# A change to a kernel

A Trainium2 kernel in Tile for eight cores. Each change is traced through the code before it is run; then its result is given, and at the end why.

## The inputs

From the reference program:

~~~python
kernel_name = 'mk_cond_seq_d2_seqx_r4_20015c'
~~~

The reference program's inputs, by name, type and shape, before any split over the cores:

~~~text
x: bfloat16 [8, 512, 288]
cond_1152: bfloat16 [8, 288]
L0_cond_P: bfloat16 [288, 64]
L0_cond_W: bfloat16 [2016, 288]
L0_cond_b: bfloat16 [2016]
L1_cond_w_adaln: bfloat16 [288, 1728]
L1_cond_b_adaln: bfloat16 [1728]
L1_cond_w_qkv: bfloat16 [288, 864]
L1_cond_b_qkv: bfloat16 [864]
L1_cond_w_proj: bfloat16 [288, 288]
L1_cond_b_proj: bfloat16 [288]
L1_cond_w_gate: bfloat16 [288, 4]
L1_cond_w1: bfloat16 [4, 288, 1152]
L1_cond_b1: bfloat16 [4, 1152]
L1_cond_w2: bfloat16 [4, 1152, 288]
L1_cond_b2: bfloat16 [4, 288]
~~~

## The kernel

This version passes the check below. Parts that the changes do not touch are left out, as marked.

~~~python
import numpy as np
from concourse import mybir
import concourse.bass as bass
F = mybir.dt.float32
BF = mybir.dt.bfloat16
H = mybir.dt.float16
I32 = mybir.dt.int32
A = mybir.AluOpType
AF = mybir.ActivationFunctionType
AX = mybir.AxisListType
PSUM = bass.MemoryType.PSUM
C8 = ("core_a", "core_b", "hbm")
# ... lines 13 to 29 left out
def kernel(tc, ins, outs):
    nc = tc.nc
    V, S, T, G, SY = nc.vector, nc.scalar, nc.tensor, nc.gpsimd, nc.sync
# ... lines 33 to 39 left out
    with tc.tile_pool(name="res", bufs=1) as res, tc.tile_pool(name="wk", bufs=2) as wk:
# ... lines 41 to 79 left out
        SY.dma_start(out=wgate[:], in_=ins["L1_cond_w_gate"][0:256, :].rearrange("(k p) n -> p k n", p=128))
        wgr = res.tile([32, 4], BF, name="wgr")
        SY.dma_start(out=wgr[:], in_=ins["L1_cond_w_gate"][256:288, :])
        b1_r = fr.tile([36, 128], BF, name="b1_r")
        SY.dma_start(out=b1_r[:], in_=ins["L1_cond_b1"][:, :].rearrange("e (m p) -> (e m) p", p=128))
        b2_sb = res.tile([4, 288], BF, name="b2_sb")
        SY.dma_start(out=b2_sb[:], in_=ins["L1_cond_b2"][:, :])
        w1_sb = res.tile([128, 2, 4, 1152], BF, name="w1_sb")
        w1r = res.tile([128, 4, 1152], BF, name="w1r")
        w2_sb = res.tile([128, 36, 288], BF, name="w2_sb")
        idf = cst[0:64, 0:64]
        cmask = cst[0:64, 64:128]
        idm3 = cst[0:64, 128:192]
        mU = cst[0:64, 192:256]
        mL = cst[0:64, 256:320]
        id24 = cst[0:64, 320:384]
        nhalf = res.tile([128, 4], F, name="nhalf")
        V.memset(nhalf[:], -0.5)
        ones1 = res.tile([1, 128], BF, name="ones1")
        V.memset(ones1[:], 1.0)
        twos1 = fr.tile([1, 8], BF, name="twos1")
        V.memset(twos1[:], 2.0)
        identh = res.tile([128, 128], H, name="identh")
        V.tensor_copy(identh[:], identb[:])
        wqk = res.tile([128, 3, 2, 16, 32], BF, name="wqk")
        va = res.tile([128, 4, 16, 20], H, name="va")
        x_rot = res.tile([128, 4, 288], F, name="x_rot")
        hT = res.tile([128, 3, 512], H, name="hT")
        q_sb = res.tile([128, 4, 512], H, name="q_sb")
        k_sb = res.tile([128, 4, 512], H, name="k_sb")
        on = res.tile([128, 4, 288], H, name="on")
        x1 = res.tile([128, 4, 288], F, name="x1")
        modc = res.tile([128, 12], F, name="modc")
        b1c = res.tile([128, 36], F, name="b1c")
        zcol = res.tile([128, 1], F, name="zcol")
        V.memset(zcol[:], 0.0)
        gmsa = res.tile([128, 288], F, name="gmsa")
# ... lines 117 to 122 stand in the diff
        ones_f = res.tile([128, 1], F, name="ones_f")
        V.memset(ones_f[:], 1.0)
        sO = res.tile([97, 3], H, name="sO")
        V.memset(sO[96:97, :], 1.0)
        bvT = res.tile([97, 3], H, name="bvT")
        V.memset(bvT[96:97, :], 1.0)
# ... lines 129 to 141 stand in the diff
                    for k in range(3):
                        kk = 97 if k == 2 else 96
                        if stage == 0 or m < 2:
                            mm(mc[0:w, ci:ci + 1], lhsT=wada[0:kk, k, col:col + w], rhs=R["sO"][0:kk, k:k + 1],
                               start=(k == 0), stop=(k == 2))
                        else:
# ... lines 148 to 154 stand in the diff
                S.activation(modc[0:96, 3:6], mc[0:96, 3:6], AF.Identity, bias=ones_f[0:96, 0:1])
            else:
                V.tensor_copy(modc[:, 6:9], mc[:, 0:3])
                V.tensor_scalar(out=modc[:, 9:12], in0=mc[:, 3:6], scalar1=1.0, scalar2=None, op0=A.add)
        def proj_bias(psp, tag, **kw):
            bw_ps = psp.tile([128, 288], F, name="bw_ps", tag=tag, **kw)[96:97, :]
            for k in range(3):
                kk = 97 if k == 0 else 96
                mm(bw_ps, lhsT=R["bvT"][0:kk, k:k + 1], rhs=wproj[0:kk, k, :], start=(k == 0), stop=(k == 2))
            V.tensor_tensor(out=wpg[96:97, 0, :], in0=bw_ps, in1=gmsa[96:97, :], op=A.mult)
        def row_stats(pool):
            st = pool.tile([128, 4, 6], F, name="st", bufs=1)
            mv = pool.tile([128, 4, 2], F, name="mv", bufs=1)
            rs = pool.tile([128, 4], F, name="rs", bufs=1)
            mean = pool.tile([128, 4], F, name="mean", bufs=1)
            for c in range(4):
                V.bn_stats(out=st[:, c, :], in_=x_rot[:, c, :])
                V.bn_aggr(out=mv[:, c, :], in_=st[:, c, :])
            V.tensor_copy(mean[:], mv[:, :, 0])
            V.tensor_scalar(out=rs[:], in0=mv[:, :, 1], scalar1=1e-6, scalar2=None, op0=A.add)
            G.tensor_tensor(out=rs[:], in0=rs[:], in1=nhalf[:], op=A.pow)
            return mean, rs
        def layernorm1(pool, psp, tags, mean, rs):
            nb = pool.tile([128, 4], F, name="nb", bufs=1)
            xh = pool.tile([128, 4, 288], H, name="xh", bufs=1)
            V.scalar_tensor_tensor(out=nb[:], in0=mean[:], scalar=-1.0, in1=rs[:], op0=A.mult, op1=A.mult)
            for b in range(2):
                c0, c1 = 2 * b, 2 * b + 1
                V.tensor_scalar(out=xh[:, c0, :], in0=x_rot[:, c0, :], scalar1=mean[:, c0:c0 + 1], scalar2=rs[:, c0:c0 + 1],
                                op0=A.subtract, op1=A.mult)
                S.activation(xh[:, c1, :], x_rot[:, c1, :], AF.Identity, scale=rs[:, c1:c1 + 1], bias=nb[:, c1:c1 + 1])
            for b in range(2):
                tp = psp.tile([96, 3, 256], H, name=f"tp{b}", tag=tags[b])
                for c in range(2):
                    for k in range(3):
# ... lines 190 to 196 stand in the diff
                                        scalar2=modc[0:96, k:k + 1], op0=A.mult, op1=A.add)
        with tc.tile_pool(name="p1", bufs=2) as p1, \
             tc.tile_pool(name="ps1", bufs=1, space=PSUM) as ps1:
            def stt(out, in0, sc_, in1, op1=A.add):
                V.scalar_tensor_tensor(out=out, in0=in0, scalar=sc_, in1=in1, op0=A.mult, op1=op1)
            plan = []
            seq = [0]
            def at(t, fn):
                plan.append((t, seq[0], fn))
                seq[0] += 1
            def silu2(rows, src_t, nm):
                th = p1.tile([rows, 288], F, name=nm + "th", bufs=1)
                S.activation(th[:], src_t[:], AF.Tanh, scale=0.5)
                o = p1.tile([rows, 288], H, name=nm + "o", bufs=1)
                V.scalar_tensor_tensor(out=o[:], in0=th[:], scalar=1.0, in1=src_t[:], op0=A.add, op1=A.mult)
                return o
            def v_a():
                R["sc"] = silu2(8, cond_sb, "sc")
            def v_b():
                wt_ps = ps1.tile([96, 3, 256], BF, name="wt_ps", tag="mi")
                for k in range(3):
                    for t in range(2):
                        T.transpose(out=wt_ps[:, k, 126 * t:126 * t + 126], in_=W_sb[:, t, 96 * k:96 * k + 96],
                                    identity=identb[0:126, 0:126])
                WT = p1.tile([96, 3, 252], BF, name="WT", bufs=1)
                S.copy(WT[:], wt_ps[:, :, 0:252])
                sct_ps = ps1.tile([96, 3, 8], H, name="sct_ps", tag="mi2")
                for k in range(3):
                    T.transpose(out=sct_ps[:, k, :], in_=R["sc"][:, 96 * k:96 * k + 96], identity=identh[0:8, 0:8])
                scT = p1.tile([96, 3, 8], H, name="scT", bufs=1)
                V.tensor_copy(scT[:], sct_ps[:])
                R["WT"], R["scT"] = WT, scT
            def v_c():
                v_ps = ps1.tile([8, 252], F, name="v_ps", tag="mi")
                for k in range(3):
                    mm(v_ps[:], lhsT=R["scT"][:, k, :], rhs=R["WT"][:, k, :], start=(k == 0), stop=False)
# ... lines 233 to 236 left out
            def v_d():
# ... lines 238 to 243 left out
                G.indirect_dma_start(out=Au[:, 1:64], out_offset=None,
# ... lines 245 to 248 left out
                for k in range(3):
                    G.tensor_copy(wqk[0:96, k, :, :, 0:18], wqkv[0:96, k, 0:576].rearrange("p (t h d) -> p t h d", t=2, h=16))
            def p_early():
                G.memset(wqk[:], 0.0)
            def p_late():
                G.memset(va[:], 1.0)
                G.memset(hT[96:128, :, :], 0.0)
                G.memset(wqkv[96:128, :, :], 0.0)
                G.memset(wpg[96:128, :, :], 0.0)
# ... lines 258 to 263 left out
            def n_gram():
                g_ps = ps1.tile([64, 64], F, name="g_ps", tag="ch")
# ... lines 266 to 274 left out
                G.tensor_tensor(out=dsc[:], in0=dg[:], in1=nhalf[0:64, 0:1], op=A.pow)
                R["G"], R["dsc"] = G_sb, dsc
            def n_pt():
                pt_ps = ps1.tile([64, 288], BF, name="pt_ps", tag="mi2")
# ... lines 279 to 285 left out
                G.tensor_copy(R["PTh"][:], PT[:, 0:64])
                R["PT"] = PT
            def n_init():
# ... lines 289 to 291 left out
                gd_ps = ps1.tile([64, 64], F, name="gd_ps", tag="ch")
                mm(gd_ps[:], lhsT=R["G"][:], rhs=X[:], start=True, stop=True)
# ... lines 294 to 298 left out
            def n_h1():
                t_ps = ps1.tile([64, 64], F, name="t_ps", tag="ch")
# ... lines 301 to 303 left out
                m_ps = ps1.tile([64, 64], F, name="m_ps", tag="ch2")
                mm(m_ps[:], lhsT=idf, rhs=idm3, start=True, stop=False)
                R["T"], R["mps"] = T_sb, m_ps
            def n_h2(half=False):
                def f():
                    Cm, m_ps = R["C"], R["mps"]
                    mm(m_ps[:], lhsT=Cm[:], rhs=R["T"][:], start=False, stop=True)
                    x_ps = ps1.tile([64, 64], F, name="x_ps", tag="xp")
# ... lines 312 to 325 left out
            def w_early_a():
                xt_ps = ps1.tile([64, 64], F, name="waxt", tag="mi2")
# ... lines 328 to 330 left out
            def w_early_b():
                w_ps = ps1.tile([64, 128], F, name="waw", tag="mi2")
# ... lines 333 to 336 left out
            def n_xt(nm):
                def f():
                    xt_ps = ps1.tile([64, 64], F, name=nm + "xt", tag="xp")
# ... lines 340 to 344 left out
            def n_w(nm, full):
                def f():
                    XT, PT = R[nm], R["PT"]
                    w_ps = ps1.tile([64, 128], F, name=nm + "w", tag="xp")
# ... lines 349 to 361 left out
            def x_t(k):
                def f():
                    if k == 0:
                        R["xT"] = p1.tile([96, 3, 512], BF, name="xT", bufs=1)
                    xt = ps1.tile([96, 512], BF, name="xt", tag="mi")
                    for c in range(4):
                        T.transpose(out=xt[:, 128 * c:128 * c + 128], in_=x_sb[:, c, 96 * k:96 * k + 96], identity=identb[:])
                    S.copy(R["xT"][:, k, :], xt[:])
                return f
            def x_stats(c):
                def f():
                    if c == 0:
                        R["st0"] = p1.tile([128, 4, 6], F, name="st0", bufs=1)
                        R["mv0"] = p1.tile([128, 4, 2], F, name="mv0", bufs=1)
                        R["m2"] = p1.tile([128, 4], F, name="m2x", bufs=1)
                        R["var0"] = p1.tile([128, 4], F, name="var0", bufs=1)
                    V.bn_stats(out=R["st0"][:, c, :], in_=x_sb[:, c, :])
                    V.bn_aggr(out=R["mv0"][:, c, :], in_=R["st0"][:, c, :])
                    if c == 3:
                        G.tensor_tensor(out=R["m2"][:], in0=R["mv0"][:, :, 0], in1=R["mv0"][:, :, 0], op=A.add)
                        G.tensor_scalar(out=R["var0"][:], in0=R["mv0"][:, :, 1], scalar1=1e-6, scalar2=None, op0=A.add)
                return f
            HS = 0.95
            t = 16.3
            for it in range(NEWTON - 1):
                if it == 2:
                    at(t - 0.1, w_early_a)
                    at(t + 0.45, w_early_b)
                at(t, n_h1)
                at(t + 0.01, x_stats(it))
                at(t + HS, n_h2(it == 1))
                if it < 3:
                    at(t + HS + 0.05, x_t(it))
                t += 2 * HS
            def n_check():
                d_ = p1.tile([64, 64], F, name="mchk", bufs=1)
                G.tensor_tensor(out=d_[:], in0=R["M"][:], in1=idm3, op=A.subtract)
                G.tensor_tensor(out=d_[:], in0=d_[:], in1=idf, op=A.subtract)
                G.tensor_tensor(out=d_[:], in0=d_[:], in1=d_[:], op=A.mult)
                R["mchk"] = d_
            def n_check2():
                mx_ = p1.tile([64, 1], F, name="mchx", bufs=1)
# ... lines 404 to 409 stand in the diff
            state = {}
            def start_w(key):
                state["n"] = state.get("n", 0) + 1
                tag = "sw" if state["n"] % 2 else ("ch2" if key == "wah" else "xp")
                s_ps = ps1.tile([64, 128], F, name="s_ps", tag=tag)
                if key == "WW":
                    mm(s_ps[:], lhsT=idf, rhs=R["WW"][:], start=True, stop=False)
                else:
                    mm(s_ps[:], lhsT=identh[0:64, 0:64], rhs=R[key][:], start=True, stop=False)
                state["s_ps"] = s_ps
            def sweep(key, lowout, last=False, ahead=None):
                def f():
                    if not state:
                        src = R[key]
                    else:
                        if "s_ps" not in state:
                            start_w(key)
                        s_ps = state.pop("s_ps")
                        Ln, Un = state["L"], state["U"]
                        mm(s_ps[:, 0:64], lhsT=Ln[:], rhs=Un[:], start=False, stop=False)
                        mm(s_ps[:, 64:128], lhsT=Un[:], rhs=Ln[:], start=False, stop=True)
                        if ahead:
                            start_w(ahead)
                        src = s_ps
                    v_ = p1.tile([64, 1], F, name="v_", tag="v_", bufs=3)
                    jk = p1.tile([64, 64], F, name="junk2", tag="junk")
                    V.tensor_tensor_reduce(out=jk[:], in0=src[:, 0:64], in1=idf, op0=A.mult, op1=A.add,
                                           scale=0.5, scalar=-0.5, accum_out=v_[:])
                    state["vp"], state["v"] = state.get("v"), v_
                    if last:
                        return
                    dt = H if lowout else F
                    Un = p1.tile([64, 64], dt, name="Un", tag="Un" + str(lowout))
                    V.tensor_tensor(out=Un[:], in0=src[:, 0:64], in1=mU, op=A.mult)
                    hp = p1.tile([64, 1], F, name="hp", tag="hp")
                    V.tensor_scalar(out=hp[:], in0=v_[:], scalar1=-0.5, scalar2=v_[:, 0:1], op0=A.is_ge, op1=A.add)
# ... lines 446 to 449 left out
                    state["L"], state["U"] = Ln, Un
# ... lines 451 to 462 left out
            def e_a():
# ... lines 464 to 466 left out
                G.tensor_copy(w1_sb[0:1, 0, :, 0:1], Au[0:1, 1:5].rearrange("p (e o) -> p e o", o=1))
                G.tensor_copy(w1r[:, 0, 0:1], zcol[:])
                G.tensor_copy(w2_sb[0:1, 0:36:9, 0:1], Au[0:1, 1:5].rearrange("p (e o) -> p e o", o=1))
# ... lines 470 to 475 left out
                at_ps = ps1.tile([64, 64], F, name="at_ps", tag="ex")
# ... lines 477 to 479 left out
                V.tensor_tensor(out=B[:], in0=Am[:], in1=at_ps[:], op=A.subtract)
                V.tensor_tensor(out=nB[:], in0=at_ps[:], in1=Am[:], op=A.subtract)
                R["B"], R["nB"] = B, nB
            def e_b():
                B, nB = R["B"], R["nB"]
                B2 = p1.tile([64, 64], F, name="B2", bufs=1)
                e_ps = ps1.tile([64, 128], F, name="e_ps0", tag="ex")
# ... lines 487 to 489 left out
            def e_c():
                B, B2 = R["B"], R["B2"]
                e_ps = ps1.tile([64, 128], F, name="e_ps1", tag="ex")
# ... lines 493 to 507 left out
                G.tensor_tensor(out=q1[:], in0=B2q[:], in1=id24, op=A.add)
                G.tensor_tensor(out=e0[:], in0=B2e[:], in1=idf, op=A.add)
                G.tensor_tensor(out=o0[:], in0=B3o[:], in1=B[:], op=A.add)
                G.tensor_tensor(out=LL[:, 0:64], in0=e0[:], in1=o0[:], op=A.add)
                G.tensor_tensor(out=LL[:, 64:128], in0=e0[:], in1=o0[:], op=A.subtract)
# ... lines 513 to 524 left out
            def e_d2():
                e_ps = ps1.tile([64, 128], F, name="e_ps2", tag="ex")
# ... lines 527 to 530 left out
            def e_q(last):
                def f():
                    RR = R["RR"]
                    e_ps = ps1.tile([64, 128], F, name="e_ps3", tag="ex")
                    if not last:
                        mm(e_ps[:, 0:64], lhsT=RR[:, 64:128], rhs=RR[:, 0:64], start=True, stop=True)
                    mm(e_ps[:, 64:128], lhsT=RR[:, 0:64], rhs=RR[:, 64:128], start=True, stop=True)
                    if last:
                        FT = res.tile([64, 64], F, name="FT")
                        V.tensor_tensor(out=FT[:], in0=e_ps[:, 64:128], in1=idf, op=A.subtract)
                        R["FT"] = FT
                    else:
                        RRn = p1.tile([64, 128], F, name="RRn", tag="RR")
                        S.copy(RRn[:], e_ps[:])
                        R["RR"] = RRn
                return f
            at(22.96, e_a)
            at(24.25, e_b)
            at(24.4, e_c)
            at(25.95, e_d1)
            at(27.52, e_d2)
            te = 29.12
            for q in range(SQ):
                at(te, e_q(q == SQ - 1))
                te += SWEEP
            def a_so():
                S.activation(sO[0:96, :].unsqueeze(2), R["scT"][:, :, bass.ds(pid, 1)], AF.Copy, scale=0.5)
                sOb = p1.tile([97, 3, 128], H, name="sOb", bufs=1)
                S.copy(sOb[:], sO[:].unsqueeze(2).to_broadcast([97, 3, 128]))
                R["sO"], R["sOb"] = sO, sOb
            def a_bt():
                bc_ps = ps1.tile([128, 8], BF, name="bc_ps", tag="mi2")
                T.transpose(out=bc_ps[:, 0:4], in_=bq_r[:].rearrange("g j d -> g (j d)"), identity=identb[0:4, 0:4])
                T.transpose(out=bc_ps[:, 4:8], in_=bk_r[:].rearrange("g j d -> g (j d)"), identity=identb[0:4, 0:4])
                S.activation(bcol[:, 0:4], bc_ps[:, 0:4], AF.Copy, scale=hd)
                S.copy(bcol[:, 4:8], bc_ps[:, 4:8])
            def a_b1():
                b1_ps = ps1.tile([128, 36], BF, name="b1_ps", tag="mi2")
                T.transpose(out=b1_ps[:], in_=b1_r[:], identity=identb[0:36, 0:36])
                S.copy(b1c[:], b1_ps[:])
            def a_bv():
                bv_ps = ps1.tile([96, 4], F, name="bv_ps", tag="mi2")
                for k in range(3):
# ... lines 574 to 581 stand in the diff
                        R["gp"] = ps1.tile([128, 288], F, name="gp", tag="mc")
                    gp = R["gp"]
                    kk = 97 if k == 2 else 96
                    mm(gp[:], lhsT=R["sOb"][0:kk, k, :], rhs=wada[0:kk, k, 288 * v6:288 * v6 + 288], start=(k == 0), stop=(k == 2))
                    if k == 2:
                        S.copy(gt[:], gp[:])
                return f
            at(14.9, a_so)
            tg = 0.0
            for v6, gt, ts_ in ((2, gmsa, (17.0, 18.9, 20.8, 21.5)), (5, gmlp, (24.45, 29.16, 32.36, 35.56))):
                for k in range(3):
                    at(ts_[k], a_g(v6, gt, k))
            at(24.42, a_bt)
            at(25.99, a_b1)
            at(29.2, a_bv)
            def x_y(k):
                def f():
                    if k == 0:
                        R["yps"] = ps1.tile([64, 512], F, name="y_ps", tag="ch")
                    mm(R["yps"][:], lhsT=P_sb[:, k, :], rhs=R["xT"][:, k, :], start=(k == 0), stop=(k == 2))
                    if k == 2:
                        R["Y0"] = res.tile([64, 512], H, name="Y0")
                        S.copy(R["Y0"][:], R["yps"][:])
                return f
            def x_z():
                X5b = p1.tile([64, 64], H, name="X5b", bufs=1)
                S.copy(X5b[:], R["wb"][:])
                z_ps = ps1.tile([64, 512], F, name="z_ps", tag="mi2")
                mm(z_ps[:], lhsT=X5b[:], rhs=R["Y0"][:], start=True, stop=True)
                zT = p1.tile([64, 512], H, name="zT", bufs=1)
                S.copy(zT[:], z_ps[:])
                R["zT"] = zT
            def x_u(hh):
                def f():
                    if hh == 0:
                        R["UT"] = p1.tile([64, 289], H, name="UT", bufs=1)
                    n = 144 + hh
                    ut_ps = ps1.tile([64, 145], F, name="ut_ps", tag="ch2")
                    mm(ut_ps[:, 0:n], lhsT=R["wb"][:], rhs=R["PT"][:, 144 * hh:144 * hh + n], start=True, stop=True)
                    S.copy(R["UT"][:, 144 * hh:144 * hh + n], ut_ps[:, 0:n])
# ... lines 622 to 628 stand in the diff
                def f():
                    r_ps = ps1.tile([128, 288], F, name="r_ps", tag=("ch", "ch2", "mi", "mi2")[c])
                    mm(r_ps[:], lhsT=identb[:], rhs=x_sb[:, c, :], start=True, stop=False)
# ... lines 632 to 638 stand in the diff
                V.tensor_scalar(out=sg0[:], in0=state["v"][:], scalar1=-0.5, scalar2=-2.0, op0=A.is_ge, op1=A.mult)
                FTs = p1.tile([64, 64], H, name="FTs", bufs=1)
                stt(FTs[:], R["FT"][:], sg0[:, 0:1], R["FT"][:])
# ... lines 642 to 648 stand in the diff
                for c in range(4):
                    mm(dm[:, c:c + 1], lhsT=R["zT"][:, 128 * c:128 * c + 128], rhs=FV[:, 288:289], start=True, stop=True)
                for c in range(4):
                    mm(R["rps"][c][:], lhsT=R["zT"][:, 128 * c:128 * c + 128], rhs=FV[:, 0:288], start=False, stop=True)
                    S.copy(x_rot[:, c, :], R["rps"][c][:])
                t_ = p1.tile([128, 4], F, name="t_", bufs=1)
                mean = p1.tile([128, 4], F, name="mean", bufs=1)
                rs = p1.tile([128, 4], F, name="rs", bufs=1)
                V.tensor_tensor(out=t_[:], in0=dm[:], in1=R["m2"][:], op=A.add)
                V.tensor_tensor(out=t_[:], in0=dm[:], in1=t_[:], op=A.mult)
                V.tensor_tensor(out=rs[:], in0=R["var0"][:], in1=t_[:], op=A.subtract)
# ... lines 660 to 677 stand in the diff
                for _, _, fn in sorted(plan, key=lambda p: (p[0], p[1])):
                    fn()
        def exact_rotation(pf, psf):
            big = 1e15
            Wm = pf.tile([64, 128], F, name="Wm")
            Uf = pf.tile([64, 64], F, name="Uf")
            Lf = pf.tile([64, 64], F, name="Lf")
            tm = pf.tile([64, 64], F, name="tm")
            vf = pf.tile([64, 1], F, name="vf")
            hf = pf.tile([64, 1], F, name="hf")
            rf = pf.tile([64, 1], F, name="rf")
            def clamp(out, in_):
                V.tensor_scalar(out=out, in0=in_, scalar1=big, scalar2=-big, op0=A.min, op1=A.max)
            def sweeps(shift):
                V.memset(Uf[:], 0.0)
                V.memset(Lf[:], 0.0)
                with tc.For_i(0, 66, 1):
                    s_ps = psf.tile([64, 128], F, name="sf")
                    mm(s_ps[:], lhsT=idf, rhs=Wm[:], start=True, stop=False)
                    mm(s_ps[:, 0:64], lhsT=Lf[:], rhs=Uf[:], start=False, stop=False)
                    mm(s_ps[:, 64:128], lhsT=Uf[:], rhs=Lf[:], start=False, stop=True)
                    V.tensor_tensor_reduce(out=tm[:], in0=s_ps[:, 0:64], in1=idf, op0=A.mult, op1=A.add,
                                           scale=0.5, scalar=(-0.5 if shift else 0.0), accum_out=vf[:])
                    if shift:
                        V.tensor_scalar(out=hf[:], in0=vf[:], scalar1=-0.5, scalar2=vf[:, 0:1], op0=A.is_ge, op1=A.add)
                    else:
                        V.tensor_copy(hf[:], vf[:])
                    V.reciprocal(rf[:], hf[:])
                    clamp(rf[:], rf[:])
                    clamp(Uf[:], s_ps[:, 0:64])
                    V.tensor_tensor(out=Uf[:], in0=Uf[:], in1=mU, op=A.mult)
                    V.tensor_scalar(out=Lf[:], in0=s_ps[:, 64:128], scalar1=rf[:, 0:1], scalar2=None, op0=A.mult)
                    clamp(Lf[:], Lf[:])
                    V.tensor_tensor(out=Lf[:], in0=Lf[:], in1=mL, op=A.mult)
            V.tensor_copy(Wm[:, 0:64], R["G"][:])
            V.tensor_copy(Wm[:, 64:128], R["G"][:])
# ... lines 714 to 716 left out
            G.tensor_tensor(out=dsf[:], in0=dsf[:], in1=nhalf[0:64, 0:1], op=A.pow)
# ... lines 718 to 765 left out
        PO = {"m": dict(offset=0), "n": dict(offset=14336)}
        def k_proj(g, hT, psp, tag, bufs, h=None):
            t0, n = (0, 512) if h is None else (256 * h, 256)
            kp = psp.tile([128, 512], F, name="kp", tag=tag, bufs=bufs, **PO.get(tag, {}))[:, 0:n]
            for k in range(3):
                mm(kp, lhsT=wqk[:, k, 1, 4 * g:4 * g + 4, :].rearrange("p j d -> p (j d)"), rhs=hT[:, k, t0:t0 + n],
                   start=(k == 0), stop=(k == 2))
            V.tensor_scalar(out=k_sb[:, g, t0:t0 + n], in0=kp, scalar1=bcol[:, 4 + g:5 + g], scalar2=None, op0=A.add)
        def q_proj(g, h, psp, tag, bufs, on_act=False):
            qp = psp.tile([128, 256], F, name="qp", tag=tag, bufs=bufs, **PO.get(tag, {}))
            for k in range(3):
                mm(qp[:], lhsT=wqk[:, k, 0, 4 * g:4 * g + 4, :].rearrange("p j d -> p (j d)"), rhs=hT[:, k, 256 * h:256 * h + 256],
                   start=(k == 0), stop=(k == 2))
            dst = q_sb[:, g, 256 * h:256 * h + 256]
            if on_act:
                S.activation(dst, qp[:], AF.Identity, scale=hd, bias=bcol[:, g:g + 1])
            else:
                V.tensor_scalar(out=dst, in0=qp[:], scalar1=hd, scalar2=bcol[:, g:g + 1], op0=A.mult, op1=A.add)
        def v_proj(c, psp, tag, bufs):
            vp = psp.tile([128, 288], F, name="vp", tag=tag, bufs=bufs, **PO.get(tag, {}))
            for k in range(3):
                mm(vp[:], lhsT=hT[:, k, 128 * c:128 * c + 128], rhs=wqkv[:, k, 576:864], start=(k == 0), stop=(k == 2))
            V.tensor_copy(va[:, c, :, 0:18], vp[:].rearrange("p (h d) -> p h d", h=16))
# ... lines 789 to 801 left out
        G.memset(oT[96:128, :, :], 0.0)
        G.memset(oT[96:97, 0, :], 1.0)
        def proj_a(h, psp, tag, bufs):
            tp = psp.tile([96, 3, 256], H, name="tpo", tag=tag, bufs=bufs, **PO.get(tag, {}))
# ... lines 806 to 809 left out
        def proj_b(h, c, psp, tag, bufs):
            pp = psp.tile([128, 288], F, name="pp", tag=tag, bufs=bufs, **PO.get(tag, {}))
# ... lines 812 to 825 left out
        def ln2_a(h):
# ... lines 827 to 831 left out
            G.tensor_tensor(out=rs2[:, b:b + 2], in0=rs2[:, b:b + 2], in1=nhalf[:, 0:2], op=A.pow)
            for c in (b, b + 1):
                V.tensor_scalar(out=xh2[:, c, :], in0=x1[:, c, :], scalar1=mv2[:, c, 0:1], scalar2=rs2[:, c:c + 1],
                                op0=A.subtract, op1=A.mult)
        def ln2_b(h, psp, tag, bufs):
            tp = psp.tile([128, 3, 256], H, name="tph", tag=tag, bufs=bufs, **PO.get(tag, {}))
# ... lines 838 to 847 left out
        def gate_a1(h, psp, tag, bufs, pool):
            lg_ps = psp.tile([128, 2, 4], F, name="lg_ps", tag=tag, bufs=bufs, **PO.get(tag, {}))
# ... lines 850 to 860 left out
            V.tensor_tensor(out=df[:], in0=mx[:, :, 0:1], in1=mx[:, :, 1:2], op=A.subtract)
            gst[h] = (lgh, mx, df)
        gst = {}
        def gate_a2(h, pool):
# ... lines 865 to 875 left out
            V.tensor_tensor(out=m2[:], in0=m2[:], in1=m1[:], op=A.subtract)
# ... lines 877 to 884 left out
        def gate_b(h, psp, tag, bufs, pool):
            cwb = gst[h]
            ct_ps = psp.tile([4, 256], BF, name="ct_ps", tag=tag, bufs=bufs, **PO.get(tag, {}))
# ... lines 888 to 892 left out
        def gate_c(h, c, cwT, psp, tag, bufs):
            bp = psp.tile([128, 288], F, name="bp", tag=tag, bufs=bufs, **PO.get(tag, {}))
# ... lines 895 to 898 left out
        def w1(h, ex, t, psp):
            if t < 3:
                for m in range(3 * t, 3 * t + 3):
                    if m % 2 == 0:
                        pair = psp.tile([128, 2, 256], F, name="hp_", bufs=5, offset=4096)
# ... lines 904 to 913 left out
        def w2(h, ex, c, psp):
            cc_ = 2 * h + c
            ep = psp.tile([128, 512], F, name="ep", bufs=2, offset=0)[:, 0:288]
# ... lines 917 to 926 left out
                V.scalar_tensor_tensor(out=last[c][:], in0=ep, scalar=cw[:, cc_, 3:4], in1=gmlp[:], op0=A.mult, op1=A.mult)
                V.tensor_tensor(out=ysend[cc_][:], in0=last[c][:], in1=a_, op=A.add)
        def W1(h, ex):
            return [(w1, h, ex, t) for t in range(4)]
        def W2(h, ex):
            return [(w2, h, ex, c) for c in range(2)]
        UNITS = (W1(0, 0) + W1(0, 1) + W2(0, 0) + W1(0, 2) + W2(0, 1) + W1(0, 3) + W2(0, 2) + W1(1, 0) + W2(0, 3)
                 + W1(1, 1) + W2(1, 0) + W1(1, 2) + W2(1, 1) + W1(1, 3)
                 + [(w2, 1, ex, c) for c in range(2) for ex in (2, 3)])
        def moe(psp, hooks={}):
            for i, (fn, h, ex, n) in enumerate(UNITS):
                fn(h, ex, n, psp)
                for hk in hooks.get(i, ()):
                    hk()
        last = [res.tile([128, 288], F, name=f"last{c}") for c in range(2)]
        flag = res.tile([1, 1], I32, name="flag")
        moe_engines = {ET.PE, ET.Activation, ET.DVE}
        ps3_pool = tc.tile_pool(name="ps3", bufs=1, space=PSUM)
        ps3 = ps3_pool.__enter__()
        p3_pool = tc.tile_pool(name="p3", bufs=1)
        p3 = p3_pool.__enter__()
        with tc.manual_schedule(engines={ET.PE, ET.Activation, ET.DVE, ET.Pool}):
            pts = {}
            def s_group(h, g, kp):
                pair = [ps3.tile([128, 2, 2, 256], F, name="sT", bufs=3, offset=4096) for _ in range(2)]
                for kk in range(2):
                    kc = 2 * kp + kk
                    for j in range(4):
                        mm(pair[j // 2][:, j % 2, kk, :], lhsT=k_sb[32 * j:32 * j + 19, g, 128 * kc:128 * kc + 128],
                           rhs=q_sb[32 * j:32 * j + 19, g, 256 * h:256 * h + 256], start=True, stop=True)
                return pair
            def do_pv(h, g):
                op_ = ps3.tile([128, 2, 4, 20], F, name="op_", tag="m", bufs=2, **PO["m"])
                pv_all(op_, lambda kc, j, qc: pts[(h, g, kc // 2, j // 2)][:, j % 2, kc % 2, 128 * qc:128 * qc + 128], h, g)
                V.tensor_copy(dens[:, 2 * h:2 * h + 2, g, :], op_[:, :, :, 18])
                normalise(op_, h, g, p3)
# ... lines 963 to 970 stand in the diff
                4: [lambda: v_proj(2, *M2), lambda: v_proj(3, *M2), lambda: q_proj(0, 1, *M2)],
                5: [lambda: do_pv(0, 0), lambda: do_pv(0, 1)],
                6: [lambda: q_proj(1, 1, *M2), lambda: do_pv(0, 2)],
                7: [lambda: q_proj(2, 1, *M2), lambda: q_proj(3, 1, *M2)],
                8: [lambda: do_pv(0, 3), lambda: proj_bias(ps3, "m", bufs=2, **PO["m"])],
                9: [lambda: proj_a(0, *M2), lambda: mod_columns(ps3, "m", 1, bufs=2, **PO["m"])],
                10: [lambda: proj_b(0, 0, *M2), lambda: proj_b(0, 1, *M2), lambda: ln2_a(0)],
                11: [lambda: do_pv(1, 0)],
                12: [lambda: ln2_b(0, *M2)],
                13: [lambda: do_pv(1, 1), lambda: gate_a1(0, *M2, p3)],
                14: [lambda: do_pv(1, 2)],
            }
# ... lines 983 to 988 stand in the diff
            for n, (h, g, kp) in enumerate(groups):
                cur = nxt
                for jp in range(2):
                    pt = p3.tile([128, 2, 2, 256], BF, name="pt", bufs=12)
                    S.activation(pt[:], cur[jp][:], AF.Exp)
                    pts[(h, g, kp, jp)] = pt
                if n + 1 < len(groups):
                    nxt = s_group(*groups[n + 1])
                for fn in extras.get(n, ()):
                    fn()
# ... lines 999 to 1004 stand in the diff
            V.tensor_tensor_reduce(out=lo_t[:], in0=lo_t[:], in1=hi_t[:], op0=A.mult, op1=A.add,
                                   scale=1.0, scalar=0.0, accum_out=oka[:, 0:1])
        def flags_b(psp, tag, bufs):
            fl_ps = psp.tile([128, 1], F, name="fl_ps", tag=tag, bufs=bufs, **PO.get(tag, {}))
            mm(fl_ps[:], lhsT=oka[:, 0:1].to_broadcast([128, 128]), rhs=ones_f[:], start=True, stop=False)
            mm(fl_ps[:], lhsT=okq[:, 0:1].to_broadcast([64, 128]), rhs=ones_f[0:64, :], start=False, stop=False)
            mm(fl_ps[:], lhsT=okq[:, 1:2].to_broadcast([64, 128]), rhs=ones_f[0:64, :], start=False, stop=True)
            V.tensor_scalar(out=fmine[:], in0=fl_ps[:].to_broadcast([128, 4]), scalar1=8192.0 + 128.0, scalar2=None, op0=A.not_equal)
        fmine = res.tile([128, 4], F, name="fmine")
        fall = res.tile([128, 8, 4], F, name="fall")
        def exchange_flags():
            with tc.collective(replica_groups=[list(range(8))], shared_outs=[fall[:]], sems=1) as cc:
                cc.remote_dma_broadcast_einops(fall[:], fmine[:], remote_sem=cc.sems[0], repeat="R p f -> S p R f")
                cc.wait_inc(cc.sems[0], 16, acquire=[fall[:]])
        def any_flag():
            V.tensor_reduce(out=flag[:], in_=fall[0:1, :, :].rearrange("p r f -> p (r f)"), axis=AX.X, op=A.max)
        evs = [res.tile([128, 8, 288], BF, name=f"every{c}") for c in range(4)]
        def send(cs, evs, ysend):
            with tc.collective(replica_groups=[list(range(8))], shared_outs=[evs[c][:] for c in cs], sems=len(cs)) as cc:
                for i, c in enumerate(cs):
                    cc.remote_dma_broadcast_einops(evs[c][:], ysend[c][:], remote_sem=cc.sems[i], repeat="R p f -> S p R f")
                for i, c in enumerate(cs):
                    cc.wait_inc(cc.sems[i], 16, acquire=[evs[c][:]])
                    SY.dma_start(out=outs[0][:, 128 * c:128 * c + 128, :].rearrange("r p n -> p r n"), in_=evs[c][:])
        with tc.manual_schedule(engines=moe_engines):
            N1 = (ps3, "n", 1)
            hooks = {0: [lambda: do_pv(1, 3), lambda: gate_a2(0, p3)],
                     1: [lambda: flags_a(p3)],
                     2: [lambda: box.update(cwT=gate_b(0, *N1, p3))],
                     3: [lambda: proj_a(1, *N1)],
                     4: [lambda: gate_c(0, 0, box["cwT"], *N1)],
                     5: [lambda: gate_c(0, 1, box["cwT"], *N1)],
                     6: [lambda: proj_b(1, 0, *N1)],
                     7: [lambda: proj_b(1, 1, *N1), lambda: ln2_a(1)],
                     8: [lambda: flags_b(*N1), exchange_flags],
                     10: [lambda: ln2_b(1, *N1)],
# ... lines 1041 to 1053 left out
        with tc.If(bad > 0):
            with tc.tile_pool(name="pf", bufs=1) as pf:
                with tc.tile_pool(name="psf", bufs=1, space=PSUM) as psf:
                    exact_rotation(pf, psf)
                with tc.tile_pool(name="psg", bufs=1, space=PSUM) as psg:
                    layernorm1(pf, psg, ("qk", "qk"), *row_stats(pf))
                    mt = pf.tile([128, 4, 128], H, name="mt")
                    G.memset(mt[:], 0.0)
                    for c in range(4):
                        v_proj(c, psg, "qk", 1)
                    for g in range(4):
                        k_proj(g, hT, psg, "qk", 1)
                        for h in range(2):
                            q_proj(g, h, psg, "qk", 1)
# ... lines 1068 to 1099 left out
                with tc.tile_pool(name="psh", bufs=1, space=PSUM) as psh:
# ... lines 1101 to 1114 left out
~~~

## The check

Each version is built for the chip and then run in the instruction-level simulator with its race detector on. The run must end, and the outputs must be finite and agree with the reference within bounds. A version can fail by a data race, a semaphore race, a deadlock, NaN or inf, wrong values, a read of memory that it has not written, or a refusal by the build. The simulator fills memory that was never written with NaN and refuses most reads of bytes that still belong to an earlier tile. Tile gives a tile its slot at its first write; tiles of one tag take their slots in the order in which the code first writes them, while other ready work may be reordered; a deadlock over slots is found when the kernel is built.

## Change 1, to the kernel above

~~~diff
--- before.py
+++ after.py
@@ -117,6 +117,7 @@
         gmlp = res.tile([128, 288], F, name="gmlp")
         bcol = res.tile([128, 8], F, name="bcol")
         wpg = res.tile([128, 3, 288], H, name="wpg")
+        okd = res.tile([64, 1], F, name="okd")
         okq = res.tile([64, 4], F, name="okq")
         oka = res.tile([128, 2], F, name="oka")
         dens = res.tile([128, 4, 4, 4], F, name="dens")
@@ -129,13 +130,13 @@
         hd = 18.0 ** -0.5
         ET = mybir.EngineType
         R = {}
-        def mod_columns(psp, tag, stage, vis=(0, 1), **kw):
-            if 0 in vis:
+        def mod_columns(psp, tag, stage, ms=(0, 1, 2), **kw):
+            if 0 in ms:
                 R["mc"] = psp.tile([128, 6], F, name="mc_ps", tag=tag, **kw)
             mc = R["mc"]
-            for vi in vis:
+            for vi in range(2):
                 v6 = (0, 1, 3, 4)[2 * stage + vi]
-                for m in range(3):
+                for m in ms:
                     ci = 3 * vi + m
                     w = 96 if stage == 0 else 128
                     col = 288 * v6 + w * m
@@ -148,7 +149,7 @@
                             for r in range(4):
                                 mm(mc[32 * r:32 * r + 32, ci:ci + 1], lhsT=wada[0:kk, k, col:col + 32],
                                    rhs=R["sO"][0:kk, k:k + 1], start=(k == 0), stop=(k == 2))
-            if 1 not in vis:
+            if 2 not in ms:
                 return
             if stage == 0:
                 S.copy(modc[0:96, 0:3], mc[0:96, 0:3])
@@ -190,7 +191,7 @@
                         T.transpose(out=tp[:, k, 128 * c:128 * c + 128], in_=xh[:, 2 * b + c, 96 * k:96 * k + 96], identity=identh[:])
                 for k in range(3):
                     dst = hT[0:96, k, 256 * b:256 * b + 256]
-                    if k == 2:
+                    if b == 1:
                         S.activation(dst, tp[:, k, :], AF.Identity, scale=modc[0:96, 3 + k:4 + k], bias=modc[0:96, k:k + 1])
                     else:
                         V.tensor_scalar(out=dst, in0=tp[:, k, :], scalar1=modc[0:96, 3 + k:4 + k],
@@ -404,6 +405,7 @@
                 V.tensor_reduce(out=mx_[:], in_=R["mchk"][:], axis=AX.X, op=A.add)
                 V.tensor_scalar(out=okq[:, 0:1], in0=mx_[:], scalar1=3e-5, scalar2=None, op0=A.is_le)
             at(t + 0.6, n_check)
+            at(27.61, n_check2)
             at(t, n_xt("wb"))
             at(24.2, n_w("wb", True))
             t_w = 25.9
@@ -574,8 +576,8 @@
                     mm(bv_ps[:, k:k + 1], lhsT=bv_1[0:1, 96 * k:96 * k + 96], rhs=ones1[0:1, 0:1], start=True, stop=True)
                 S.copy(bvT[0:96, :], bv_ps[:, 0:3])
                 R["bvT"] = bvT
-            def mods(vi):
-                return lambda: mod_columns(ps1, "mc", 0, (vi,))
+            def mods(m):
+                return lambda: mod_columns(ps1, "mc", 0, (m,))
             def a_g(v6, gt, k):
                 def f():
                     if k == 0:
@@ -622,7 +624,7 @@
                 return f
             for k in range(3):
                 at((27.54, 30.76, 33.96)[k], x_y(k))
-            at(35.57, x_z)
+            at(37.15, x_z)
             at(25.96, x_u(0))
             at(27.6, x_u(1))
             def x_pre(c):
@@ -632,7 +634,7 @@
                     R.setdefault("rps", []).append(r_ps)
                 return f
             def x_rotate():
-                for c in range(1, 4):
+                for c in range(4):
                     x_pre(c)()
                 sg0 = p1.tile([64, 1], F, name="sg0", bufs=1)
                 sg = p1.tile([64, 1], F, name="sg", bufs=1)
@@ -642,7 +644,7 @@
                 V.tensor_scalar(out=sg[:], in0=sg0[:], scalar1=1.0, scalar2=None, op0=A.add)
                 fv_ps = ps1.tile([64, 289], F, name="fv_ps", tag="sw")
                 mm(fv_ps[:], lhsT=FTs[:], rhs=R["UT"][:], start=True, stop=True)
-                mods(1)()
+                mods(2)()
                 FV = p1.tile([64, 289], H, name="FV", bufs=1)
                 V.tensor_scalar(out=FV[:], in0=fv_ps[:], scalar1=sg[:, 0:1], scalar2=None, op0=A.mult)
                 dm = ps1.tile([128, 4], F, name="dm_ps", tag="sw")
@@ -660,18 +662,17 @@
                 G.tensor_tensor(out=rs[:], in0=rs[:], in1=nhalf[:], op=A.pow)
                 V.tensor_tensor(out=mean[:], in0=dm[:], in1=R["mv0"][:, :, 0], op=A.add)
                 layernorm1(p1, ps1, ("xp", "ex"), mean, rs)
-                n_check2()
                 dv = p1.tile([64, 2], F, name="dv", bufs=1)
-                V.tensor_tensor(out=dv[:, 0:1], in0=state["v"][:], in1=state["vp"][:], op=A.subtract)
-                V.tensor_scalar(out=dv[:, 1:2], in0=state["v"][:], scalar1=0.5, scalar2=None, op0=A.add)
-                V.tensor_tensor(out=dv[:], in0=dv[:], in1=dv[:], op=A.mult)
-                V.tensor_scalar(out=dv[:, 0:1], in0=dv[:, 0:1], scalar1=9.0, scalar2=1e-13, op0=A.mult, op1=A.add)
-                V.tensor_tensor(out=okq[:, 1:2], in0=dv[:, 1:2], in1=dv[:, 0:1], op=A.is_gt)
+                G.tensor_tensor(out=dv[:, 0:1], in0=state["v"][:], in1=state["vp"][:], op=A.subtract)
+                G.tensor_scalar(out=dv[:, 1:2], in0=state["v"][:], scalar1=0.5, scalar2=None, op0=A.add)
+                G.tensor_tensor(out=dv[:], in0=dv[:], in1=dv[:], op=A.mult)
+                G.tensor_scalar(out=dv[:, 0:1], in0=dv[:, 0:1], scalar1=9.0, scalar2=1e-13, op0=A.mult, op1=A.add)
+                G.tensor_tensor(out=okd[:], in0=dv[:, 1:2], in1=dv[:, 0:1], op=A.subtract)
             def a_wp():
                 for k in range(3):
                     G.tensor_tensor(out=wpg[0:96, k, :], in0=wproj[0:96, k, :], in1=gmsa[0:96, :], op=A.mult)
-            at(37.2, mods(0))
-            at(37.3, x_pre(0))
+            at(35.57, mods(0))
+            at(37.2, mods(1))
             at(max(t_s, te) + 0.2, x_rotate)
             at(37.0, a_wp)
             with tc.manual_schedule(engines={ET.PE, ET.Activation, ET.DVE, ET.Pool}):
@@ -963,8 +964,8 @@
             M2 = (ps3, "m", 2)
             box = {}
             extras = {
-                -1: [lambda: k_proj(0, hT, *M2, h=1)],
-                0: [lambda: k_proj(1, hT, *M2), lambda: q_proj(1, 0, *M2)],
+                -1: [lambda: k_proj(1, hT, *M2)],
+                0: [lambda: q_proj(1, 0, *M2)],
                 1: [lambda: k_proj(2, hT, *M2), lambda: q_proj(2, 0, *M2)],
                 2: [lambda: v_proj(0, *M2), lambda: v_proj(1, *M2)],
                 3: [lambda: k_proj(3, hT, *M2), lambda: q_proj(3, 0, *M2)],
@@ -983,6 +984,7 @@
             groups = [(h, g, kp) for h in range(2) for g in range(4) for kp in range(2)]
             k_proj(0, hT, *M2, h=0)
             q_proj(0, 0, *M2, on_act=True)
+            k_proj(0, hT, *M2, h=1)
             nxt = s_group(*groups[0])
             for fn in extras[-1]:
                 fn()
@@ -999,6 +1001,7 @@
         def flags_a(pool):
             lo_t = pool.tile([128, 64], F, name="lo_t", bufs=1)
             hi_t = pool.tile([128, 64], F, name="hi_t", bufs=1)
+            V.tensor_scalar(out=okq[:, 1:2], in0=okd[:], scalar1=0.0, scalar2=None, op0=A.is_gt)
             dflat = dens[:].rearrange("p a b c -> p (a b c)")
             V.tensor_scalar(out=lo_t[:], in0=dflat, scalar1=1e-28, scalar2=None, op0=A.is_ge)
             V.tensor_scalar(out=hi_t[:], in0=dflat, scalar1=1e30, scalar2=None, op0=A.is_le)
~~~

### Trace

1. The hunks, in order.
   - `okd` is a new `res` tile, [64, 1] fp32.
   - `mod_columns` takes `ms` (row blocks m) in place of `vis` (vi). It touches PSUM `mc_ps` (tag "mc") and `modc`.
   - `layernorm1` picks ScalarE for b == 1 and VectorE for b == 0, instead of ScalarE for k == 2.
   - `n_check2` is planned at 27.61 and its call in `x_rotate` goes. It writes `okq[:, 0:1]`.
   - `mods` now carries m.
   - `x_z` moves from 35.57 to 37.15 (tag "mi2").
   - `x_pre(0)` moves into `x_rotate` (tag "ch"), and `mods(2)` replaces `mods(1)` there.
   - The `dv` arithmetic moves to GpSimd and ends in `okd`. Planned calls are `mods(0)` at 35.57 and `mods(1)` at 37.2.
   - `k_proj(0, h=1)` moves ahead of the first `s_group`, and `k_proj(1)` into extras[-1] (tag "m").
   - `flags_a` writes `okq[:, 1:2]` from `okd`.

2. `mod_columns`: does every column get written once, with sound accumulation? Stage 0, `ms=(0,)` creates the tile and writes ci = 0 and 3 (vi = 0, 1), three matmuls each. `ms=(1,)` writes ci = 1 and 4, and `ms=(2,)` writes 2 and 5. All six are present before `S.copy(modc[0:96, 0:3], ...)`, which is reached only when 2 is in `ms`. Each column runs k = 0, 1, 2 before the next begins. The Trainium skill says a `first_mm` clears bits over the bank and not data, so finished columns keep their sums; no column is open when another starts. The source columns 288*v6 + 96*m are unchanged. Stage 1, called as `mod_columns(ps3, "m", 1, bufs=2, ...)`, takes the default (0, 1, 2), so it creates the tile, runs all columns and evacuates.

3. Tag "mc": one slot, held from 35.57 until `x_rotate`. Who else writes it? `gp` for gmsa ends at 20.8, and `gp` for gmlp runs at 24.45, 29.16 and 32.36. Only `ts_[k]` for k < 3 is used, so 35.56 never occurs. The last `gp` reader is `S.copy(gt[:], gp[:])` at 32.36, earlier in PE and ScalarE order than `mods(0)`. No waiting cycle arises. `R["sO"]` is set at 14.9.

4. When does `x_rotate` run? `max(t_s, te) + 0.2` has parts not printed. The earlier code indexed `R["rps"][c]` for four c, with `x_pre(0)` planned at 37.3 and only 1..3 inside. It could build only if `x_rotate` came after 37.3. So 37.15 (`x_z`) and 37.2 (`mods(1)`) both precede it. `R["zT"]`, `R["mc"]` and columns 0, 1, 3, 4 exist.

5. `x_pre` tags, c = 0..3: "ch", "ch2", "mi", "mi2". The last "ch" tile is `y_ps`, copied by ScalarE at 33.96. "mi2" holds `z_ps` at 37.15, whose reader `S.copy(zT[:], z_ps[:])` is in the same function. Each earlier tile is thus read before its successor's first write in program order. The four `r_ps` groups stay open with `start=True, stop=False`. The intervening matmuls go to "sw" and "mc". Are these other banks? Tags mi, mi2, ch, ch2, xp, sw, ex and mc make eight, one bank each, so no `first_mm` disturbs an open group. `rps` is appended in the order 0, 1, 2, 3, matching its index.

6. `x_z` later: its inputs `R["wb"]` and `Y0` (33.96) are older still. The consumers of `zT` are only `dm` and the rotation matmuls in `x_rotate`. Closed.

7. `n_check2` at 27.61: is `R["mchk"]` set? `n_check` sits at t + 0.6 with t = 16.3 + 1.9*(NEWTON - 1). `x_stats(3)` must run to create `var0`, so there are at least four trips and t is at least 23.9. `n_w("wb")` at 24.2 reads what `n_xt("wb")` at t sets, so t is at most 24.2. Hence t = 23.9 and `n_check` is at 24.5, ahead of 27.61. The one-slot `mchx` tile is allocated once.

8. `layernorm1`: b = 0 reads `tp0` (tag "xp") three times on VectorE; b = 1 reads `tp1` (tag "ex") three times on ScalarE. Each is 3*256*2 = 1536 bytes, inside one bank. Can the two engines collide on PSUM? They now read different banks, which the skill's collision rule allows. `hT` writes are columns 0:256 and 256:512 for k = 0..2: full and disjoint. The scale and bias operands are [96, 1] fp32 columns of `modc`, evacuated earlier by `mods(2)`. In the fallback both tiles share "qk" on one slot: `tp0` has its three VectorE reads before `tp1`'s transposes, so it drains.

9. `dv` on GpSimd: are the operands legal? `state["v"]`, `state["vp"]`, `dv` and `okd` are SBUF, so the no-PSUM rule is met. Subtract, add and mult are ordinary; `G.tensor_scalar` with a second immediate op adds only another ALU step. `dv` column 0 and column 1 are both written before the [64, 2] square. The `v_` tag has three slots, and no sweep follows the last one, so the last two values survive. Each core works on its own 16 partitions, so the skill's warning about GpSimd reading another core's partitions does not apply; the VectorE-to-GpSimd dependency is tracked by tile.

10. `okd` to `okq`: the old test was `dv1 > dv0`; the new one is `dv1 - dv0 > 0`. With dv1 near 0.25 or larger against about 1e-13, the sign agrees. Who writes `okq[:, 1:2]` before `flags_b` reads it? `flags_a` at hook 1, and `flags_b` is at hook 8. Column 0 comes from step 7. The total stays 8192 + 64 + 64 = 8320, equal to the constant 8192 + 128. `okd` lives in `res`, so closing `p1` does not free it. The GpSimd producer precedes the VectorE reader in the program and needs nothing from it.

11. Projections, tag "m" with two slots: kp(0, h0), qp(0, 0), kp(0, h1) reusing the first slot after its VectorE evacuation, then kp(1). The first `s_group` (0, 0, 0) reads keys 0:256 and the second (0, 0, 1) keys 256:512; both are written ahead. At n = 0 the extras run q(1, 0); at n = 1 group (0, 1, 0) needs k(1) and q(1, 0), both issued. At n = 3 group (0, 2, 0) needs k(2) and q(2, 0), from extras[1]. The last groups' extras are untouched.

12. Weighing: no step leaves a fault. The riskiest new access is `flags_a`'s VectorE read of `okd` across engines and pool lifetimes, closed by `okd = res.tile(...)` and the earlier `G.tensor_tensor(out=okd[:], ...)`. Second is the split `mc` tile, closed by column-at-a-time groups and the `if 2 not in ms: return`. Hidden callers of `mod_columns` in omitted lines cannot be checked. The forecast is that the version passes.

Verdict before the run: it passes the check (chance of passing: 91 in 100).

### Result

The version passed the check.

## Why change 1 passed

A near version was refused by the build:

~~~text
AssertionError: tensor_tensor on nc.gpsimd: is_gt with in0 dt.float32, in1 dt.float32 and out dt.float32 has no Pool-engine datapath: with a floating-point out the Pool engine runs only pow, or add, subtract and mult on floating-point inputs (neuron-cc: NCC_IBIR766 "the Pool engine only supports pow/add/subtract/mult for float TensorTensor", or NCC_IXCG966 / NCC_IXCG083 when in0 is a 32- or 64-bit integer); use nc.vector.tensor_tensor
~~~

From that version to this one:

~~~diff
--- before.py
+++ after.py
@@ -118,4 +118,5 @@
         bcol = res.tile([128, 8], F, name="bcol")
         wpg = res.tile([128, 3, 288], H, name="wpg")
+        okd = res.tile([64, 1], F, name="okd")
         okq = res.tile([64, 4], F, name="okq")
         oka = res.tile([128, 2], F, name="oka")
@@ -403,5 +404,5 @@
                 mx_ = p1.tile([64, 1], F, name="mchx", bufs=1)
                 V.tensor_reduce(out=mx_[:], in_=R["mchk"][:], axis=AX.X, op=A.add)
-                G.tensor_scalar(out=okq[:, 0:1], in0=mx_[:], scalar1=3e-5, scalar2=None, op0=A.is_le)
+                V.tensor_scalar(out=okq[:, 0:1], in0=mx_[:], scalar1=3e-5, scalar2=None, op0=A.is_le)
             at(t + 0.6, n_check)
             at(27.61, n_check2)
@@ -667,5 +668,5 @@
                 G.tensor_tensor(out=dv[:], in0=dv[:], in1=dv[:], op=A.mult)
                 G.tensor_scalar(out=dv[:, 0:1], in0=dv[:, 0:1], scalar1=9.0, scalar2=1e-13, op0=A.mult, op1=A.add)
-                G.tensor_tensor(out=okq[:, 1:2], in0=dv[:, 1:2], in1=dv[:, 0:1], op=A.is_gt)
+                G.tensor_tensor(out=okd[:], in0=dv[:, 1:2], in1=dv[:, 0:1], op=A.subtract)
             def a_wp():
                 for k in range(3):
@@ -1001,4 +1002,5 @@
             lo_t = pool.tile([128, 64], F, name="lo_t", bufs=1)
             hi_t = pool.tile([128, 64], F, name="hi_t", bufs=1)
+            V.tensor_scalar(out=okq[:, 1:2], in0=okd[:], scalar1=0.0, scalar2=None, op0=A.is_gt)
             dflat = dens[:].rearrange("p a b c -> p (a b c)")
             V.tensor_scalar(out=lo_t[:], in0=dflat, scalar1=1e-28, scalar2=None, op0=A.is_ge)
~~~

The riskiest spot is the pass/fail test whose arithmetic moves to GpSimd. With fp32 out, the message says the Pool engine runs only pow, add, subtract and mult for a two-tensor op. This version ends its Pool chain on a legal op, `G.tensor_tensor(out=okd[:], in0=dv[:, 1:2], in1=dv[:, 0:1], op=A.subtract)`, and leaves the comparison to VectorE: `V.tensor_scalar(out=okq[:, 1:2], in0=okd[:], scalar1=0.0, scalar2=None, op0=A.is_gt)`.

The near version wrote `okq[:, 1:2]` directly with `G.tensor_tensor(... op=A.is_gt)`, and the build refused exactly that: `is_gt` with fp32 inputs and output on `nc.gpsimd`. It also had `G.tensor_scalar(out=okq[:, 0:1], ... op0=A.is_le)`; the message names only the tensor_tensor form, so whether that line would be refused is not shown. The rule comes from the message.

The value survives the split: `dv1 - dv0 > 0` stands for `dv1 > dv0`. `okd` is a `res` tile, so it outlives `p1`, and `flags_a` (hook 1) fills `okq[:, 1:2]` before `flags_b` (hook 8) reads it.

The other moves hold too: `mod_columns` finishes each column before the next and returns early until block 2, and `k_proj(0, hT, *M2, h=1)` precedes the first `s_group`.

On a chip. No chip run of this version is shown, and a pass in the simulator leaves that open.

The trace in hindsight. Step 9 reached the deciding lines and found the Pool chain legal, but by calling the ops "ordinary", without the rule that an fp32 comparison of two tensors is refused there. Step 10 closed the sign and lifetime of `okd`.

Step 10 has no support in the printed code for "With dv1 near 0.25 or larger against about 1e-13": dv1 is (v + 0.5) squared, with v data-dependent, and dv0 is nine times a squared difference plus 1e-13. The equivalence of the tests does not need those sizes.

Step 5 counts "eight" PSUM tags from printed names, with other lines left out; step 7's t = 23.9 also leans on partly omitted bodies. The pass shows that neither doubt did harm in the simulator. Step 7 is also wrong that `x_stats(3)` must run "to create `var0`": the tile is made at c == 0, and the c == 3 call writes it, which still calls for four trips.

To carry over. When scalar checks move from VectorE to GpSimd, check each op against what Pool accepts: with a floating-point out its tensor_tensor takes only pow, add, subtract and mult, so a `tensor_tensor` comparison of two fp32 tensors into an fp32 out must stay on VectorE.
